# A change to a kernel

A Trainium2 kernel in raw Bass. Each change is traced through the code before it is run; then its result is given, and at the end why.

## The inputs

From the reference program:

~~~python
kernel_name = 'mk_decoder_postln_d1_seqx_r8_0944d7'
~~~

The reference program's inputs, by name, type and shape:

~~~text
x: float32 [4, 256, 256]
ctx_1024: float32 [4, 256, 128]
L0_attn_wq: float32 [256, 256]
L0_attn_bq: float32 [256]
L0_attn_wk: float32 [256, 256]
L0_attn_bk: float32 [256]
L0_attn_wv: float32 [256, 256]
L0_attn_bv: float32 [256]
L0_attn_wg: float32 [256, 256]
L0_attn_bg: float32 [256]
L0_attn_wo: float32 [256, 256]
L0_attn_bo: float32 [256]
L0_attn_gn_w: float32 [256]
L0_attn_gn_b: float32 [256]
L0_attn_gamma: float32 [16]
L0_xattn_in_proj_w: float32 [256, 128]
L0_xattn_conv_w: float32 [256, 4]
L0_xattn_conv_b: float32 [256]
L0_xattn_x_proj_w: float32 [40, 256]
L0_xattn_dt_proj_w: float32 [256, 8]
L0_xattn_dt_proj_b: float32 [256]
L0_xattn_A_log: float32 [256, 16]
L0_xattn_D: float32 [256]
L0_ffn_Wg: float32 [8, 256]
L0_ffn_W1: float32 [896, 256]
L0_ffn_W2: float32 [256, 896]
L0_ffn_W3: float32 [896, 256]
L0_ffn_A1: float32 [8, 32, 256]
L0_ffn_B1: float32 [8, 896, 32]
L0_ffn_A2: float32 [8, 32, 896]
L0_ffn_B2: float32 [8, 256, 32]
L0_ffn_A3: float32 [8, 32, 256]
L0_ffn_B3: float32 [8, 896, 32]
~~~

## The kernel

This version passes the check below. Parts that the changes do not touch are left out, as marked.

~~~python
import concourse.bass as bass
from concourse import mybir
from contextlib import ExitStack
B, S, H = 4, 256, 256
P = 128
NT, NH2 = S // P, H // P
HEADS, DH = 16, 16
GH = P // DH
DI, DS, DR, DC = 256, 16, 8, 4
# ... lines 10 to 20 stand in the diff
               ("dtb", 2), ("D", 2), ("alog", 2 * DS)):
    VEC[_n] = (_at, _at + _w)
    _at += _w
NVEC = _at
# ... lines 25 to 36 left out
PER = dict(
    x_in=16, xn_in=16, ctx_in=16, bc_out=16, b_in0=64, b_in1=64, c_in0=64, c_in1=64, y_out=16,
    gen_filled=21,
    conv_in=3, conv_step=6, conv_tanh=1, u_ready=1, dbl_ready=1, dt_parts=4, dt_exp=1, dt_log=1, dt_step=4,
    du_ready=1, decay_ready=2 * DS, drive_ready=UNITS, state_ready=UNITS, out_ready=UNITS,
    y_init=2, y_part=UNITS + 1, zT_ready=1,
# ... lines 43 to 53 stand in the diff
            KN=("kd_ready", 1), DT=("dt_parts", 4), GATE=("gate_lin", 2), KV=("kv_ready", 1))
FIRST = ("IN", "Q", "DBL", "DT", "K", "V", "KN", "GATE", "KV")
LATER = ("IN", "Q", "K", "V", "DBL", "KN", "DT", "GATE", "KV")
GEN_END = [("sc_ready", i + 1) for i in range(8)] + [("gn_step", 6), ("gn_step", 9), ("r1_ready", 1), ("zT_ready", 1)]
# ... lines 58 to 61 left out
MAIN = [(0, 0), (1, 0), (0, 1), (1, 1), (2, 0), (3, 0), (2, 1), (3, 1), (4, 0), (5, 0), (4, 1), (5, 1), (6, 0), (6, 1)]
XF = [("xl_ready", 1), ("lg_ready", 1), ("rtT_ready", 1), ("mk_ready", 1), ("mk_ready", 2), ("rw_ready", 1)] + [("q3_ready", n + 1) for n in range(len(MAIN))]
X_X2, X_LG, X_RT, X_MK, X_MD, X_RW, X_MAIN = range(7)
XF_BANK = [1, 0, 2, 0, 2, 0] + [(m + 1) % 2 for m, _ in MAIN]
SPLITS = {0: 0, 1: 2, 2: 4, 3: 6, 7: 8, 9: 10, 11: 12, 12: 14}
SCANS = [[0], [1], [2], [3, 4], [5], [6], [7], [8, 9], [10], [11, 12], [13, 14], [15], [], []]
PARTS = ((0, 0), (0, 1), (1, 0))
POOL_MASKED = (2, 3)
AM_ORDER = [0, 2, 1, 3]
LAG = 2
def decoder_layer(nc, x, xT, ctxT, vec, rows, gamma, wattn, wssm, wdt, wroute, wff, wsp, out):
# ... lines 73 to 76 left out
    AX = mybir.AxisListType
    with ExitStack() as ctx:
        def sb(name, *shape, dtype=f32):
            return ctx.enter_context(nc.sbuf_tensor(name, list(shape), dtype))
# ... lines 81 to 83 left out
        bc_dram = nc.dram_tensor("bc_dram", (B, 2 * DS, S), f32, kind="Internal").ap()
# ... lines 85 to 93 left out
        wroute_sb = sb("wroute_sb", P, 2, E)
# ... lines 95 to 103 left out
        wsplit = sb("wsplit", P, 2, len(SPLIT), 2, F, dtype=f32r)
# ... lines 105 to 111 left out
        slots8 = sb("slots8", P, E)
# ... lines 113 to 116 left out
        ctx_sb = sb("ctx_sb", P, S)
        xpad = sb("xpad", P, 2, S + DC - 1)
        cv = sb("cv", P, 2, S)
        u = sb("u", P, 2, S)
        dbl = sb("dbl", DR + 2 * DS, S)
        yT = sb("yT", P, 2, S)
        dt_abs = yT
        dt_w = sb("dt_w", P, 2, S)
        dt_ln = dt_abs
        delta = dt_w
        du = cv
        brow = sb("brow", P, 2, UN, S)
        crow = sb("crow", P, 2, UN, S)
        decay = sb("decay", P, 2, UN, S)
        ring = sb("ring", P, RING, UN, S)
        dt_pos = ring[:, 3]
        dt_e = ring[:, 1]
        cth = ring[:, 1]
        zT = yT
        xT_sb = sb("xT_sb", P, 2, S)
        xn_sb = sb("xn_sb", P, NT, H)
        q_sb = sb("q_sb", P, 2, S)
        qm = sb("qm", P, 2, 4, P)
        qd = sb("qd", P, 2, P)
        kT = sb("kT", P, 2, S)
        fth = sb("fth", P, 2, S)
        glin = fth
        gth = sb("gth", P, 2, S)
# ... lines 145 to 174 left out
        x2s = sb("x2s", P, 2, 2, S, dtype=f32r)
        lg = sb("lg", P, NT, E)
        le = sb("le", P, NT, E)
        pr = sb("pr", P, NT, E)
# ... lines 179 to 189 stand in the diff
        keep = sb("keep", P, NT, H)
# ... lines 191 to 197 stand in the diff
        am_full = tiles(0, 4).rearrange("p (k n t) -> p k n t", k=4, n=2)
# ... lines 199 to 205 stand in the diff
        xsums = [xsum[:, m] for m in range(2)]
        xsums += [sc[:, s // 2, 2 * (s % 2):2 * (s % 2) + 2].rearrange("p h i -> p (h i)") for s in range(4)]
        xsums += [qd[:].rearrange("p t i -> p (t i)")]
        r3 = keep
        st3 = sb("st3", P, NT, 6)
        ve3 = sb("ve3", P, NT)
        mv3 = sb("mv3", P, NT, 2)
        rs3 = sb("rs3", P, NT)
        yo = keep
        gen = [ps(f"gen{i}", P, 512) for i in range(2)]
        xf = [ps(f"xf{i}", P, 2, S) for i in range(2)]
        a2p = [ps(f"a2p{i}", P, 2, S) for i in range(2)]
        ret = ps("ret", P, 2, S)
        acc = ps("acc", P, 2, S)
        xf.append(acc)
        wflat = wsplit[:].rearrange("p q w t f -> p q w (t f)")
        sem = {n: ctx.enter_context(nc.semaphore(n)) for n in PER}
# ... lines 223 to 226 left out
        def need(eng, name, b, n):
            value = b * PER[name] + n
            if not (isinstance(value, int) and value == 0):
                eng.wait_ge(sem[name], value + (name in GIVEN))
# ... lines 231 to 240 left out
        def _(sp):
# ... lines 242 to 253 left out
            sp.dma_start(pow_dram, powrow.unsqueeze(1).broadcast_to([HEADS, P, 2 * P])).then_inc(sem["pow_out"], 16)
# ... lines 255 to 272 left out
            def spread(b):
# ... lines 274 to 278 left out
                for c in range(DS // UN):
                    need(sp, "drive_ready", b, max(2 * c - 2, 0))
                    sp.dma_start(brow[:, c % 2], of(bc_dram, b)[c * UN:(c + 1) * UN].partition_broadcast(P)
                                 ).then_inc(sem[f"b_in{c % 2}"], 16)
                    need(sp, "out_ready", b, max(2 * c - 2, 0))
                    sp.dma_start(crow[:, c % 2], of(bc_dram, b)[DS + c * UN:DS + (c + 1) * UN].partition_broadcast(P)
# ... lines 285 to 297 left out
            def store(fb):
                need(sp, "y_ready", fb, 2)
# ... lines 300 to 311 left out
        def _(pool):
            pc = sem["pool_const"]
            pool.memset(powrow, 0.0).then_inc(sem["pow_step"], 1)
            pool.memset(xpad[:], 0.0).then_inc(pc, 1)
            pool.memset(ident[:], 0.0).then_inc(pc, 1)
            pool.memset(headblk[:], 1.0).then_inc(pc, 1)
            pool.memset(mhalf[:], -0.5).then_inc(pc, 1)
            pool.memset(decay[:], 0.0).then_inc(pc, 1)
            pool.wait_ge(pc, 5)
            pool.affine_select(out=ident[:], in_=ident[:], compare_op=ALU.not_equal, fill=1.0, base=0,
                               pattern=[[-1, P]], channel_multiplier=1).then_inc(pc, 1)
            blk = headblk[:].rearrange("p (g r) -> p g r", r=DH)
            pool.affine_select(out=blk, in_=blk, compare_op=ALU.is_ge, fill=0.0, base=0,
                               pattern=[[-DH, GH], [0, DH]], channel_multiplier=1).then_inc(pc, 1)
            pool.memset(spread_raw, 0.0).then_inc(pc, 1)
            pool.wait_ge(pc, 8)
            pool.affine_select(out=blk, in_=blk, compare_op=ALU.is_ge, fill=0.0, base=DH - 1,
                               pattern=[[DH, GH], [0, DH]], channel_multiplier=-1).then_inc(pc, 1)
            pool.memset(vpad[:], 0.0).then_inc(pc, 1)
# ... lines 331 to 355 stand in the diff
                    cs = slice(c * BLOCK, (c + 1) * BLOCK)
                    pool.wait_ge(sem["w_high"], k + 1)
                    pool.tensor_tensor(wflat[:, 1, w, cs], raw[w % 2][:, cs], wflat[:, 0, w, cs], ALU.subtract
                                       ).then_inc(sem["w_low"], 1)
            def bias(b):
                need(pool, "q_ready", b, 2)
                if isinstance(b, int):
                    pool.wait_ge(sem["mask_in"], 48)
                    pool.wait_ge(sem["w_rows"], 16)
                pool.tensor_tensor(qd[:], q_sb[:, :, P:], qdec[:], ALU.mult).then_inc(sem["qd_ready"], 1)
                need(pool, "xn_in", b, 16)
                pool.tensor_tensor(xb[:], xn_sb[:], bo_row.unsqueeze(1).broadcast_to([P, NT, H]), ALU.add
                                   ).then_inc(sem["xb_ready"], 1)
            def root(b, src, dst, ready, n, done):
                need(pool, ready, b, n)
                pool.tensor_tensor(dst[:], src[:], mhalf[:], ALU.pow).then_inc(sem[done], 1)
            def masked(b, i):
                t, chunk, h0 = i // 4, i % 2, 4 * (i // 2 % 2)
                need(pool, "gen_filled", b, G_SC + i - 1)
                pool.tensor_tensor(qm[:, i % 2], q_sb[:, t, chunk * P:(chunk + 1) * P].unsqueeze(1).broadcast_to([P, 4, P]),
                                   headblk[:].rearrange("p (h d) -> p h d", d=DH)[:, h0:h0 + 4, 0:1].broadcast_to([P, 4, P]),
                                   ALU.mult).then_inc(sem["qm_pool"], 1)
# ... lines 378 to 391 stand in the diff
                    for i in (2, 3):
                        need(pool, "amh_ready", fb, i + 1)
                        slot = AM_ORDER[i]
                        pool.tensor_tensor(am[:, 1, slot], am_full[:, slot], am[:, 0, slot], ALU.subtract
                                           ).then_inc(sem["aml_pool"], 1)
                for n, (m, k) in enumerate(MAIN):
                    if b is not None:
                        if n == 7:
                            root(b, gvar, grs, "gn_step", 9, "gn_pow")
                        if n == 8:
                            need(pool, "ro_lin", b, 2)
                            need(pool, "gate_ready", b, 1)
# ... lines 404 to 429 stand in the diff
                                               ).then_inc(sem["xsum_ready"], 1)
                    if b is not None and n == 13:
                        root(b, ve, rs, "r2_ready", 9, "r2_pow")
# ... lines 433 to 439 stand in the diff
        def _(act):
            act.wait_ge(sem["w_vec"], 16)
            act.activation(nega[:], v_("alog").rearrange("p (j n) -> p j n", j=2), ACT.Exp).then_inc(sem["act_const"], 1)
            act.wait_ge(sem["dve_const"], 4)
            act.wait_ge(sem["pool_const"], 1)
            def decays(b, i):
                j, c = i % 2, i // 2
                if i == 0:
                    need(act, "dt_step", b, 4)
                need(act, "state_ready", b, max(i - 1, 0))
                for n in range(UN):
                    s_ = c * UN + n
                    act.activation(decay[:, i % 2, n, 1:], delta[:, j, 1:], ACT.Exp, scale=nega[:, j, s_:s_ + 1]
                                   ).then_inc(sem["decay_ready"], 1)
            def bank(b, name):
                i = G_Z if name == "Z" else order(b).index(name)
                need(act, "gen_filled", b, i + 1)
                return v3(gen[i % 2][:], S)
            def conv_input(b):
                g = bank(b, "IN")
                act.activation(xpad[:, :, DC - 1:], g, ACT.Copy).then_inc(sem["conv_in"], 1)
                for j in range(2):
                    act.activation(cv[:, j], g[:, j], ACT.Identity, bias=cbh[:, j:j + 1],
# ... lines 463 to 466 left out
            def queries(b):
                g = bank(b, "Q")
                need(act, "qd_ready", b, 0)
                for t in range(2):
                    act.activation(q_sb[:, t], g[:, t], ACT.Identity, bias=v_("bq")[:, t:t + 1]).then_inc(sem["q_ready"], 1)
            def keys(b):
                g = bank(b, "K")
                for t in range(2):
                    act.activation(kT[:, t], g[:, t], ACT.Identity, bias=v_("bk")[:, t:t + 1]).then_inc(sem["k_ready"], 1)
            def low_rank(b):
                g = bank(b, "DBL")
                need(act, "bc_out", b, 0)
                act.activation(dbl[:], g[0:DR + 2 * DS, 0], ACT.Copy).then_inc(sem["dbl_ready"], 1)
            def positive(b, g):
                for j in range(2):
                    act.activation(dt_pos[:, j], g[:, j], ACT.Relu, bias=v_("dtb")[:, j:j + 1]).then_inc(sem["dt_parts"], 1)
            def softplus(b):
                g = bank(b, "DT")
                for j in range(2):
                    act.activation(dt_abs[:, j], g[:, j], ACT.Abs, bias=v_("dtb")[:, j:j + 1]).then_inc(sem["dt_parts"], 1)
# ... lines 487 to 491 left out
                act.activation(dt_ln[:], dt_e, ACT.Ln, bias=1.0).then_inc(sem["dt_log"], 1)
                if not isinstance(b, int):
                    positive(b, g)
            def gate_linear(b):
                g = bank(b, "GATE")
                for t in range(2):
                    act.activation(glin[:, t], g[:, t], ACT.Identity, bias=bgh[:, t:t + 1], scale=0.5
# ... lines 499 to 502 left out
            def start_y(b):
                for j in range(2):
                    act.activation(yT[:, j], u[:, j], ACT.Copy, scale=v_("D")[:, j:j + 1]).then_inc(sem["y_init"], 1)
            def z_columns(b):
                g = bank(b, "Z")
                act.activation(zT[:], g, ACT.Copy, scale=0.5).then_inc(sem["zT_ready"], 1)
            def normed(b, src, dst, ready, done):
                need(act, ready, b, 1)
                for t in range(NT):
                    act.activation(dst[:, t], src[:, t], ACT.Identity, bias=nm[:, t:t + 1], scale=rs[:, t:t + 1]
                                   ).then_inc(sem[done], 1)
            def am_high(fb, which):
                for i in which:
                    need(act, "am_ready", fb, i + 1)
                    act.activation(am[:, 0, AM_ORDER[i]], am_full[:, AM_ORDER[i]], ACT.Copy).then_inc(sem["amh_ready"], 1)
            def masked(b, i):
                t, chunk = i // 4, i % 2
                need(act, "gen_filled", b, G_SC + i - 1 if i >= 2 else 0)
                if i == 0:
                    need(act, "q_ready", b, 2)
                for h in range(4):
                    row = DH * (4 * (i // 2 % 2) + h)
                    last = act.activation(qm[:, i % 2, h], q_sb[:, t, chunk * P:(chunk + 1) * P], ACT.Copy,
                                          scale=headblk[:, row:row + 1])
                last.then_inc(sem["qm_ready"], 1)
            def split_high(blocks):
                for k in blocks:
# ... lines 530 to 533 left out
                    act.activation(wflat[:, 0, w, cs], raw[w % 2][:, cs], ACT.Copy).then_inc(sem["w_high"], 1)
            def first(b):
# ... lines 536 to 541 left out
                act.wait_ge(sem["pool_const"], CONSTS)
# ... lines 543 to 546 left out
                masked(b, 0)
                masked(b, 1)
                start_y(b)
                act.activation(spreadw[:].rearrange("q i p -> q (i p)"), spread_raw, ACT.Copy).then_inc(sem["spread_const"], 1)
            def later(b, fb):
# ... lines 552 to 554 left out
                if fb is not None:
                    need(act, "xf_filled", fb, X_X2 + 1)
                    need(act, "xs_ready", fb, 0)
                    act.wait_ge(sem["w_low_b3"], PER_W)
                    act.activation(x2T, xf[XF_BANK[X_X2]][:], ACT.Copy).then_inc(sem["x2T_ready"], 1)
                    act.activation(x2s[:, 0], xf[XF_BANK[X_X2]][:], ACT.Copy).then_inc(sem["x2T_ready"], 1)
                if b is not None:
                    conv_tanh(b)
                    keys(b)
                    masked(b, 0)
                if fb is not None:
                    need(act, "rt_step", fb, 2)
                    act.activation(le[:], lg[:], ACT.Exp).then_inc(sem["lg_exp"], 1)
                if b is not None:
                    low_rank(b)
                    softplus(b)
                    masked(b, 1)
                    gate_linear(b)
                need(act, "xf_filled", fb, X_RT + 1)
                act.activation(rtT[:], xf[XF_BANK[X_RT]][0:NR, 0], ACT.Copy).then_inc(sem["rtT_ready"], 1)
                need(act, "a2_ready", fb, 0)
                for i in range(2):
                    need(act, "xf_filled", fb, X_MK + i + 1)
# ... lines 578 to 584 stand in the diff
                    decays(b, 0)
                am_high(fb, (2, 3))
                if b is not None:
                    decays(b, 1)
            def stage(b, fb):
# ... lines 590 to 593 left out
                for n in range(len(MAIN)):
                    if fb is not None:
                        need(act, "xf_filled", fb, X_MAIN + n + 1)
                        need(act, "s_ready", fb, max(n - 1, 0))
                        if n == 0 and b is not None:
                            need(act, "gate_ready", b, 1)
                        act.activation(fth[:, n % 2], xf[XF_BANK[X_MAIN + n]][:, 0], ACT.Tanh, scale=0.5
                                       ).then_inc(sem["th_ready"], 1)
                    if b is not None:
                        if n in (1, 2):
                            masked(b, 2 * n + 2)
                            masked(b, 2 * n + 3)
                        if n == 0 and fb is not None:
                            start_y(b)
                        for i in SCANS[n]:
                            if i + 2 < UNITS:
                                decays(b, i + 2)
                        if n == 7:
                            need(act, "gn_step", b, 12)
                            for t in range(2):
                                act.activation(rlin[:, t], ret[:, t], ACT.Identity, bias=gshift[:, t:t + 1],
# ... lines 615 to 628 left out
                    if fb is not None and n == 4:
                        need(act, "r3_ready", fb, 0)
                        need(act, "y_out", fb, 0)
                        act.activation(keep[:], x2[:], ACT.Copy).then_inc(sem["keep_ready"], 1)
# ... lines 633 to 637 left out
        def _(pe):
# ... lines 639 to 648 left out
            def xf_free(fb, i):
                before = [k for k in range(i) if XF_BANK[k] == XF_BANK[i]]
# ... lines 651 to 653 left out
                else:
                    need(pe, ("q3_ready", "q3_ready", "r3_ready")[XF_BANK[i]], fb, 0)
# ... lines 656 to 704 left out
            def flip_add(cols, src, first, last):
                for t in range(NT):
                    done = mm(acc[:, t, cols], src[:, t * P:(t + 1) * P], ident[:], is_transpose=True,
                              start=(first and t == 0), stop=last)
                return done
            def start_y(b, fb):
# ... lines 711 to 715 left out
                last.then_inc(sem["y_part"], 1)
            def add_states(b, i):
                need(pe, "out_ready", b, i + 1)
                j = i % 2
                for s in range(UN):
                    last = flip_add(slice(j * P, (j + 1) * P), ring[:, i % RING, s], False, i >= UNITS - 2 and s == UN - 1)
                last.then_inc(sem["y_part"], 1)
            def base(fb, n):
                m, k = MAIN[n]
# ... lines 725 to 730 left out
                for half in range(2):
                    for t in range(2):
                        for i, (wp, xp) in enumerate(PARTS):
                            mm(xf[XF_BANK[X_MAIN + n]][:, half], wsplit[:, wp, half, t, m * P:(m + 1) * P], x2s[:, xp, t],
                               start=(half == 0 and t == 0 and i == 0), stop=False)
            def hidden(fb, n, based):
                m, k = MAIN[n]
                if k == 1:
                    xf_free(fb, X_MAIN + n)
                o = xf[XF_BANK[X_MAIN + n]]
# ... lines 741 to 749 left out
                        for wp, xp in PARTS:
                            last = mm(o[:, half], wsplit[:, wp, 2 + half, t, fs_], am[:, xp, 2 * half + k, t], start=False,
                                      stop=(t == 1 and wp == 1))
# ... lines 753 to 759 stand in the diff
                    last = mm(a2p[k][:, t], A2[:, m, t * P:(t + 1) * P], xs[:, n % 4], start=(m == 0 and t == 0),
                              stop=(m == FM - 1))
                last.then_inc(sem["xs_used"], 1)
            def down(fb, m):
                need(pe, "xsum_ready", fb, m + 1)
                for t in range(NT):
# ... lines 766 to 772 stand in the diff
                t, chunk = i // 4, i % 2
                gen_free(b, G_SC + i)
                if i == 0:
                    need(pe, "k_ready", b, 2)
                if i in POOL_MASKED:
                    need(pe, "qm_pool", b, POOL_MASKED.index(i) + 1)
                else:
                    need(pe, "qm_ready", b, i + 1 - sum(k < i for k in POOL_MASKED))
# ... lines 781 to 815 left out
            def first(b):
# ... lines 817 to 826 left out
                pe.wait_ge(sem["pool_const"], CONSTS)
# ... lines 828 to 830 left out
            def later(b, fb):
# ... lines 832 to 837 left out
                o = xf[XF_BANK[X_X2]]
# ... lines 839 to 847 left out
                for t in range(NT):
                    for k in range(2):
                        last = mm(xf[XF_BANK[X_LG]][:, 0, t * E:(t + 1) * E], x2T[:, k, t * P:(t + 1) * P], wroute_sb[:, k],
# ... lines 851 to 857 left out
                need(pe, "a2_ready", fb, 0)
                expert_inputs(0, A1)
                if b is not None:
                    step_size(b)
                expert_inputs(1, A3)
                if b is not None:
# ... lines 864 to 870 stand in the diff
                if b is not None:
                    chunk_state(b)
                need(pe, "rtT_ready", fb, 1)
# ... lines 874 to 877 left out
                spread_rows(fb, X_RW)
# ... lines 879 to 882 left out
            def stage(b, fb):
# ... lines 884 to 887 left out
                for n in range(len(MAIN)):
                    if fb is not None:
                        if n == len(MAIN) - 1:
# ... lines 891 to 896 left out
                    if fb is not None and n >= LAG:
                        shrink(fb, n - LAG + (n == len(MAIN) - 1))
                    if b is not None:
                        if n == len(MAIN) - 1:
                            token_z(b)
                        if fb is not None:
                            if n == 0:
                                start_y(b, fb)
                            else:
                                for i in SCANS[n - 1]:
# ... lines 907 to 920 left out
                        if fb is None:
                            if n == 0:
                                start_y(b, fb)
                            for i in SCANS[n]:
# ... lines 925 to 933 left out
                if fb is not None:
                    if b is not None:
                        need(pe, "r2_ready", b, 2)
                    else:
                        need(pe, "r3_ready", fb, 0)
                    for m in range(FM - 1):
                        down(fb, m)
                    shrink(fb, len(MAIN) - 1)
                    down(fb, FM - 1)
                    need(pe, "a2_ready", fb, 3)
                    for t in range(NT):
                        for k in range(2):
                            last = mm(acc[:, t], a2m[:, 0, k, t * P:(t + 1) * P], B2[:, k], start=False, stop=(k == 1))
                    last.then_inc(sem["down_done"], 1)
            batches(pe, stage)
        @block.vector
        def _(dve):
# ... lines 951 to 957 left out
            while known < P:
                dve.wait_ge(sem["pow_step"], 2 + known.bit_length() - 1)
                dve.tensor_scalar(powrow[:, one + 1 + known:one + 1 + 2 * known], powrow[:, one + 1:one + 1 + known],
                                  powrow[:, one + known:one + known + 1], None, ALU.mult).then_inc(sem["pow_step"], 1)
                known *= 2
            dve.wait_ge(sem["w_vec"], 16)
            dve.tensor_scalar(bgh[:], v_("bg"), 0.5, None, ALU.mult).then_inc(dc, 1)
            dve.tensor_scalar(cwh[:].rearrange("p j k -> p (j k)"), v_("cw"), 0.5, None, ALU.mult).then_inc(dc, 1)
            dve.tensor_scalar(cbh[:], v_("cb"), 0.5, None, ALU.mult).then_inc(dc, 1)
            dve.wait_ge(sem["act_const"], 1)
            dve.tensor_scalar(nega[:], nega[:], -1.0, None, ALU.mult).then_inc(dc, 1)
# ... lines 969 to 974 left out
            def conv(b):
                need(dve, "conv_in", b, 3)
                for k in range(DC - 1):
                    for j in range(2):
# ... lines 979 to 981 left out
                        dve.scalar_tensor_tensor(cv[:, j], xpad[:, j, k:k + S], cwh[:, j, k:k + 1], cv[:, j],
                                                 ALU.mult, ALU.add).then_inc(sem["conv_step"], 1)
                need(dve, "conv_tanh", b, 1)
                dve.scalar_tensor_tensor(u[:], cth, 1.0, cv[:], ALU.add, ALU.mult).then_inc(sem["u_ready"], 1)
            def token_values(b):
                g = bank(b, "V", H)
                pairs = lambda ap: ap.rearrange("p (w a d) -> p w a d", a=2, d=DH)
                for t in range(NT):
                    for p_ in range(2):
                        dve.tensor_tensor(pairs(vpad[:, t, p_])[:, :, p_], pairs(g[:, t])[:, :, p_],
                                          pairs(bv_row)[:, :, p_], ALU.add).then_inc(sem["v_ready"], 1)
            def token_keys(b):
                g = bank(b, "KN", H)
                heads = lambda ap: ap.rearrange("p (h d) -> p h d", d=DH)
                dve.tensor_tensor(heads(kd), heads(g[:, 0]), dmask[:, :, P - 1:P].broadcast_to([P, HEADS, DH]), ALU.mult
                                  ).then_inc(sem["kd_ready"], 1)
            def step_size(b):
                need(dve, "dt_exp", b, 1)
                dve.tensor_scalar(dt_w[:], dt_e, 1.0, -1.0, ALU.add, ALU.add).then_inc(sem["dt_step"], 1)
                need(dve, "dt_step", b, 1)
                dve.tensor_tensor(dt_w[:], dt_e, dt_w[:], ALU.subtract).then_inc(sem["dt_step"], 1)
                need(dve, "dt_step", b, 2)
                need(dve, "dt_log", b, 1)
                dve.tensor_tensor(dt_w[:], dt_w[:], dt_ln[:], ALU.add).then_inc(sem["dt_step"], 1)
# ... lines 1006 to 1011 stand in the diff
                                  ).then_inc(sem["kv_ready"], 1)
# ... lines 1013 to 1018 stand in the diff
                need(dve, "drive_ready", b, i + 1)
                unit = flat(ring[:, i % RING])
                dve.tensor_tensor_scan(unit, flat(decay[:, i % 2]), unit, 0.0,
                                       ALU.mult, ALU.add).then_inc(sem["state_ready"], 1)
            def times_c(b, i):
# ... lines 1024 to 1027 left out
                unit = ring[:, i % RING]
                dve.tensor_tensor(unit, unit, crow[:, c % 2], ALU.mult).then_inc(sem["out_ready"], 1)
            def decayed(b, i):
# ... lines 1031 to 1033 left out
                dve.tensor_tensor(sc[:, i % 2], gen[(G_SC + i) % 2][:].rearrange("p (h i) -> p h i", h=4),
                                  dmask[:, h0:h0 + 4], ALU.mult).then_inc(sem["sc_ready"], 1)
            def masked_inputs(fb, which):
                for i in which:
                    slot = AM_ORDER[i]
                    need(dve, "mk_ready", fb, slot % 2 + 1)
                    dve.tensor_tensor(am_full[:, slot], a2p[slot // 2][:], mkT[:, slot % 2], ALU.mult
                                      ).then_inc(sem["am_ready"], 1)
            def norm_stats(b, src, st_, mv_, ve_, ready, n):
                need(dve, ready, b, n)
                for t in range(NT):
                    dve.bn_stats(st_[:, t], src[:, t]).then_inc(sem[ready], 1)
                need(dve, ready, b, n + 2)
                dve.memset(ve_[:], EPS).then_inc(sem[ready], 1)
                for t in range(NT):
                    dve.bn_aggr(mv_[:, t], st_[:, t]).then_inc(sem[ready], 1)
                need(dve, ready, b, n + 5)
                dve.tensor_tensor(ve_[:], mv_[:, :, 1], ve_[:], ALU.add).then_inc(sem[ready], 1)
            def norm_shift(b, mv_, rs_, nm_, pow_, done):
                need(dve, pow_, b, 1)
                dve.scalar_tensor_tensor(nm_[:], mv_[:, :, 0], -1.0, rs_[:], ALU.mult, ALU.mult).then_inc(sem[done], 1)
            def norm_apply(b, src, mv_, rs_, dst, pow_, done):
                need(dve, pow_, b, 1)
                for t in range(NT):
                    dve.tensor_scalar(dst[:, t], src[:, t], mv_[:, t, 0:1], rs_[:, t:t + 1], ALU.subtract, ALU.mult
                                      ).then_inc(sem[done], 1)
            def first(b):
# ... lines 1061 to 1063 left out
                dve.wait_ge(sem["pool_const"], CONSTS)
                token_values(b)
            def later(b, fb):
# ... lines 1067 to 1070 left out
                dve.tensor_tensor(x2s[:, 1], xf[XF_BANK[X_X2]][:], x2s[:, 0], ALU.subtract).then_inc(sem["xl_ready"], 1)
# ... lines 1072 to 1081 left out
                for i in range(2):
                    need(dve, "amh_ready", fb, i + 1)
                    slot = AM_ORDER[i]
                    dve.tensor_tensor(am[:, 1, slot], am_full[:, slot], am[:, 0, slot], ALU.subtract
# ... lines 1086 to 1089 left out
            def split_low(blocks):
                for k in blocks:
# ... lines 1092 to 1094 left out
                    dve.tensor_tensor(wflat[:, 1, w, cs], raw[w % 2][:, cs], wflat[:, 0, w, cs], ALU.subtract
                                      ).then_inc(sem["w_low_b3"], 1)
            def stage(b, fb):
                if fb is None:
                    first(b)
                else:
                    later(b, fb)
# ... lines 1102 to 1107 stand in the diff
                        token_keys(b)
                        times_c(b, 0)
                        chunk_state(b)
# ... lines 1111 to 1113 left out
                    if units and not last and not (n == 0 and fb is None):
                        times_c(b, units[0])
                    if n == 0 and fb is None:
                        gate_silu(b)
                    if fb is not None:
                        o = xf[XF_BANK[X_MAIN + n]]
                        need(dve, "th_ready", fb, n + 1)
                        dve.scalar_tensor_tensor(fs[:, n % 2], fth[:, n % 2], 1.0, o[:, 0], ALU.add, ALU.mult
# ... lines 1122 to 1135 stand in the diff
                        if n == 4:
                            need(dve, "av_done", b, 8)
                            for t in range(2):
# ... lines 1139 to 1143 left out
                        if n == 5:
                            need(dve, "gen_filled", b, G_MEAN + 1)
                            dve.tensor_tensor(gavg[:], gen[G_MEAN % 2][:, 0:4].rearrange("p (t s) -> p t s", t=2), geps[:],
                                              ALU.add).then_inc(sem["gn_step"], 1)
                            need(dve, "gn_step", b, 6)
                            dve.tensor_tensor(gdev[:], gmv[:, :, 0], gavg[:, :, 0], ALU.subtract).then_inc(sem["gn_step"], 1)
                            need(dve, "gn_step", b, 7)
                            dve.tensor_tensor(gsq[:], gdev[:], gdev[:], ALU.mult).then_inc(sem["gn_step"], 1)
                        if n == 6:
                            need(dve, "gen_filled", b, G_VAR + 1)
                            dve.tensor_tensor(gvar[:], gen[G_VAR % 2][:, 0:2], gavg[:, :, 1], ALU.add).then_inc(sem["gn_step"], 1)
                        if n == 7:
                            need(dve, "gn_pow", b, 1)
                            dve.tensor_tensor(gscale[:], grs[:], v_("gnw"), ALU.mult).then_inc(sem["gn_step"], 1)
                            need(dve, "gn_step", b, 10)
                            dve.tensor_tensor(gms[:], gscale[:], gavg[:, :, 0], ALU.mult).then_inc(sem["gn_step"], 1)
                            need(dve, "gn_step", b, 11)
                            dve.tensor_tensor(gshift[:], v_("gnb"), gms[:], ALU.subtract).then_inc(sem["gn_step"], 1)
                        if n == 10:
# ... lines 1163 to 1165 left out
                            dve.tensor_tensor(r1[:], g, xb[:], ALU.add).then_inc(sem["r1_ready"], 1)
                            norm_stats(b, r1, st, mv, ve, "r1_ready", 1)
                        if n == 11 and fb is None:
                            split_low(range(2 * PER_W, 3 * PER_W - 2))
                        if n == 12:
                            need(dve, "z_tanh", b, 1)
                            dve.scalar_tensor_tensor(zs[:], zth[:], 1.0, x1[:], ALU.add, ALU.mult).then_inc(sem["r2_ready"], 1)
                            if fb is None:
                                split_low(range(3 * PER_W - 2, 3 * PER_W))
                        if n == 13:
                            need(dve, "y_part", b, UNITS + 1)
                            need(dve, "zT_ready", b, 1)
                            dve.tensor_tensor(r2[:], acc[:], zT[:], ALU.mult).then_inc(sem["r2_ready"], 1)
                            need(dve, "r2_ready", b, 2)
                            dve.tensor_tensor(r2[:], r2[:], x1[:], ALU.add).then_inc(sem["r2_ready"], 1)
                            if fb is not None:
                                second_input(fb, 0)
                            norm_stats(b, r2, st, mv, ve, "r2_ready", 3)
                    elif n == 13:
                        second_input(fb, 0)
                if fb is not None:
                    second_input(fb, 1)
                    need(dve, "a2_ready", fb, 2)
                    dve.tensor_tensor(a2m[:, 0], a2m[:, 0], a2m[:, 1], ALU.add).then_inc(sem["a2_ready"], 1)
                if b is not None:
                    norm_shift(b, mv, rs, nm, "r2_pow", "r2_shift")
# ... lines 1192 to 1199 stand in the diff
                need(dve, "mk1_ready", fb, 1)
                dve.tensor_tensor(a2m[:, k], a2p[k][:], mkT[:, k], ALU.mult).then_inc(sem["a2_ready"], 1)
            def route(b, part_):
                step = [2 * part_]
                def did(ins):
                    step[0] += 1
                    ins.then_inc(sem["rt_step"], 1)
                    need(dve, "rt_step", b, step[0])
                wide = lambda ap: ap.unsqueeze(2).broadcast_to([P, NT, E])
                if part_ == 0:
                    need(dve, "xf_filled", b, X_LG + 1)
                    dve.tensor_copy(lg[:], xf[XF_BANK[X_LG]][:, 0, 0:NT * E].rearrange("p (t e) -> p t e", t=NT)
                                    ).then_inc(sem["lg_ready"], 1)
                    need(dve, "lg_ready", b, 1)
                    did(dve.tensor_reduce(t1[:], lg[:], AX.X, ALU.max))
# ... lines 1215 to 1239 stand in the diff
    import concourse.bacc as bacc
    from concourse import mybir
    from concourse.bass_utils import run_bass_kernel_spmd
# ... lines 1243 to 1253 left out
    lora = lambda m: m.transpose(0, 2, 1).reshape(E * R, -1)
# ... lines 1255 to 1257 left out
    arrays = {
        "x": x.reshape(B, NT, P, H).transpose(0, 2, 1, 3),
        "xT": x.transpose(0, 2, 1).reshape(B, 2, P, S).transpose(0, 2, 1, 3),
# ... lines 1261 to 1267 left out
    args = [nc.dram_tensor(k, v.shape, mybir.dt.from_np(v.dtype), kind="ExternalInput").ap() for k, v in arrays.items()]
# ... lines 1269 to 1271 left out
    return got.transpose(0, 2, 1, 3).reshape(B, S, H)
~~~

## The check

Each version is built for the chip and then run in the instruction-level simulator with its race detector on. The run must end, and the outputs must be finite and agree with the reference within bounds. A version can fail by a data race, a semaphore race, a deadlock, NaN or inf, wrong values, a read of memory that it has not written, or a refusal by the build. The simulator fills memory that was never written with NaN and refuses most reads of bytes that still belong to an earlier tile.

## Change 1, to the kernel above

~~~diff
--- before.py
+++ after.py
@@ -10,11 +10,11 @@
 E, R, F = 8, 32, 896
 FM = F // P
 EPS = 1e-5
-NR = 2 * E + 4
+NR = 2 * E + 2
 UN = 2
 UNITS = 2 * DS // UN
 RING = 4
-CONSTS = 20 + E
+CONSTS = 18 + E
 VEC = {}
 _at = 0
 for _n, _w in (("bq", 2), ("bk", 2), ("bg", 2), ("gnw", 2), ("gnb", 2), ("cw", 2 * DC), ("cb", 2),
@@ -43,11 +43,11 @@
     q_ready=2, qm_ready=6, qm_pool=2, qd_ready=1, k_ready=2, gate_lin=2, gate_tanh=1, gate_ready=1, v_ready=4, kd_ready=1,
     kv_ready=1, sc_ready=8, av_done=8, gn_step=12, gn_pow=1, ro_lin=2, ro_ready=1, xb_ready=1,
     r1_ready=7, r1_pow=1, r1_shift=1, r2_shift=1, x1_ready=2, z_tanh=1, r2_ready=9, r2_pow=1, x2_ready=2, x2T_ready=2,
-    lg_ready=1, lg_exp=1, rt_step=24,
+    lg_ready=1, lg_exp=1, rt_step=22,
     xf_filled=20, a_filled=2, rtT_ready=1, mk_ready=2, rw_ready=1, keep_ready=1, mk1_ready=1,
     xl_ready=1, am_ready=4, amh_ready=4, aml_ready=2, aml_pool=2,
-    th_ready=14, s_ready=14, q3_ready=14, xs_ready=14, xsum_ready=7, xs_used=14,
-    a2_ready=3, down_done=1, r3_ready=7, r3_pow=1, y_ready=2,
+    th_ready=14, s_ready=14, q3_ready=14, xs_ready=7, xsum_ready=7, xs_used=14,
+    a2_ready=3, down_done=1, r3_ready=8, r3_pow=1, y_ready=2,
 )
 GIVEN = ("xs_used", "xsum_ready", "r3_ready", "a2_ready", "xs_ready", "s_ready", "q3_ready", "y_out")
 READ = dict(IN=("conv_in", 3), Q=("q_ready", 2), K=("k_ready", 2), V=("v_ready", 4), DBL=("dbl_ready", 1),
@@ -179,11 +179,12 @@
         eq = sb("eq", P, NT, E)
         mk1 = sb("mk1", P, NT, E)
         rt = sb("rt", P, NT, NR)
-        mk0, md, rwh, rwl = rt[:, :, 0:E], rt[:, :, E:2 * E], rt[:, :, 2 * E:2 * E + 2], rt[:, :, 2 * E + 2:]
-        rw = sb("rw", P, NT, 2)
-        rwr = sb("rwr", P, NT, 2, dtype=f32r)
+        mk0, md, ratio_high, ratio_low = rt[:, :, 0:E], rt[:, :, E:2 * E], rt[:, :, 2 * E], rt[:, :, 2 * E + 1]
+        share = sb("share", P, NT)
+        ratio = sb("ratio", P, NT)
+        ratio_r = sb("ratio_r", P, NT, dtype=f32r)
         rtT = sb("rtT", NR, S, dtype=f32r)
-        spreadw = sb("spreadw", NR, 6, P, dtype=f32r)
+        spreadw = sb("spreadw", NR, 5, P, dtype=f32r)
         t1 = sb("t1", P, NT)
         t2 = sb("t2", P, NT)
         top = sb("top", P, NT, 2)
@@ -191,7 +192,7 @@
         powrow = keep[0:HEADS, 0]
         work = sb("work", P, 14 * S)
         raw = [work[:, i * 2 * F:(i + 1) * 2 * F] for i in range(2)]
-        spread_raw = work[0:NR, 4 * 2 * S:4 * 2 * S + 6 * P]
+        spread_raw = work[0:NR, 4 * 2 * S:4 * 2 * S + 5 * P]
         tiles = lambda i, n: work[:, 2 * S * i:2 * S * (i + n)]
         xs = tiles(0, 2).rearrange("p (n t) -> p n t", n=4)
         a2m = tiles(2, 2).rearrange("p (k n t) -> p k n t", k=2, n=2)
@@ -199,7 +200,7 @@
         mkT = tiles(4, 2).rearrange("p (k n t) -> p k n t", k=2, n=2)
         fq = tiles(6, 1).rearrange("p (n t) -> p n t", n=2)
         x2T = fq
-        rwT = sb("rwT", P, 2, S)
+        ratioT = sb("ratioT", P, S)
         am = sb("am", P, 2, 4, 2, S, dtype=f32r)
         fs = fth
         xsum = sb("xsum", P, 2, S)
@@ -331,25 +332,15 @@
             pool.memset(geps[:], 0.0).then_inc(pc, 1)
             for e_ in range(E):
                 pool.memset(slots8[:, e_:e_ + 1], float(E - e_)).then_inc(pc, 1)
-            for i in range(8):
-                view = spread_raw[:, min(i, 2 + i % 2 + 2) * P:(min(i, 2 + i % 2 + 2) + 1) * P].rearrange("q (e r) -> q e r", r=R)
+            for i in range(6):
+                view = spread_raw[:, min(i, 4) * P:(min(i, 4) + 1) * P].rearrange("q (e r) -> q e r", r=R)
                 step, base = (-1, -(E * (i // 2) + 4 * (i % 2))) if i < 4 else (0, -(2 * E + i - 4))
-                if i == 6:
-                    pool.wait_ge(pc, 17 + E)
+                if i == 5:
+                    pool.wait_ge(pc, 16 + E)
                 pool.affine_select(out=view, in_=view, compare_op=ALU.not_equal, fill=1.0, base=base,
                                    pattern=[[step, 4], [0, R]], channel_multiplier=1).then_inc(pc, 1)
-            pool.wait_ge(pc, 19 + E)
+            pool.wait_ge(pc, 17 + E)
             pool.tensor_scalar_mul(headavg[:], headblk[:], 1.0 / DH).then_inc(pc, 1)
-            def drive_unit(b, i):
-                j, c = i % 2, i // 2
-                if i == 0:
-                    need(pool, "du_ready", b, 1)
-                if j == 0:
-                    need(pool, f"b_in{c % 2}", b, 16 * (c // 2 + 1))
-                if i >= RING:
-                    need(pool, "y_part", b, i - RING + 2)
-                pool.tensor_tensor(ring[:, i % RING], du[:, j].unsqueeze(1).broadcast_to([P, UN, S]),
-                                   brow[:, c % 2], ALU.mult).then_inc(sem["drive_ready"], 1)
             def split_low(blocks):
                 for k in blocks:
                     w, c = SPLIT_ORDER[k] // PER_W, SPLIT_ORDER[k] % PER_W
@@ -378,14 +369,9 @@
             def stage(b, fb):
                 if b is not None and not isinstance(b, int):
                     bias(b)
-                if b is not None:
-                    need(pool, "dt_step", b, 4)
-                    pool.tensor_tensor(du[:], delta[:], u[:], ALU.mult).then_inc(sem["du_ready"], 1)
-                    drive_unit(b, 0)
-                    drive_unit(b, 1)
-                    if fb is not None:
-                        for i in POOL_MASKED:
-                            masked(b, i)
+                if b is not None and fb is not None:
+                    for i in POOL_MASKED:
+                        masked(b, i)
                 if fb is not None:
                     need(pool, "am_ready", fb, 4)
                     pool.tensor_tensor(mkT[:, 1], mkT[:, 0], mkT[:, 1], ALU.add).then_inc(sem["mk1_ready"], 1)
@@ -404,26 +390,22 @@
                             pool.tensor_tensor(ro[:], rlin[:], gate[:], ALU.mult).then_inc(sem["ro_ready"], 1)
                         if n == 11:
                             root(b, ve, rs, "r1_ready", 7, "r1_pow")
-                        for i in SCANS[n]:
-                            if i + 2 < UNITS:
-                                drive_unit(b, i + 2)
-                            if n == 0 and fb is None:
-                                bias(b)
-                                for k_ in POOL_MASKED:
-                                    masked(b, k_)
+                        if n == 0 and fb is None:
+                            bias(b)
+                            for k_ in POOL_MASKED:
+                                masked(b, k_)
                         if fb is None and n - 1 in SPLITS and SPLITS[n - 1] < 2 * PER_W:
                             split_low(range(SPLITS[n - 1], SPLITS[n - 1] + 2))
                     if fb is not None:
-                        need(pool, "q3_ready", fb, n + 1)
-                        if n == 0:
-                            need(pool, "rw_ready", fb, 1)
-                        need(pool, "xs_used", fb, max(n - 3, 0))
-                        need(pool, "xsum_ready", fb, MAIN[n - 4][0] + 1 if n >= 4 else 0)
-                        pool.tensor_tensor(xs[:, n % 4], fq[:, n % 2], rwT[:, k], ALU.mult).then_inc(sem["xs_ready"], 1)
-                    if fb is not None:
                         if k == 1:
+                            if m == 0:
+                                need(pool, "rw_ready", fb, 1)
+                            need(pool, "q3_ready", fb, n + 1)
+                            need(pool, "xs_used", fb, max(n - 3, 0))
+                            need(pool, "xsum_ready", fb, MAIN[n - 4][0] + 1 if n >= 4 else 0)
+                            pool.tensor_tensor(xs[:, n % 4], fq[:, m % 2], ratioT[:], ALU.mult).then_inc(sem["xs_ready"], 1)
                             first = MAIN.index((m, 0))
-                            need(pool, "xs_ready", fb, n + 1)
+                            need(pool, "xs_ready", fb, m + 1)
                             if b is not None and m == 2:
                                 need(pool, "av_done", b, 8)
                             pool.tensor_tensor(xsums[m], xs[:, first % 4], xs[:, n % 4], ALU.add
@@ -433,7 +415,7 @@
                         if fb is None:
                             split_low(range(3 * PER_W, BLOCKS))
                 if fb is not None:
-                    root(fb, ve3, rs3, "r3_ready", 7, "r3_pow")
+                    root(fb, ve3, rs3, "r3_ready", 8, "r3_pow")
             pool.wait_ge(pc, CONSTS)
             batches(pool, stage)
         @block.scalar
@@ -578,7 +560,7 @@
                     act.activation(mkT[:, i], xf[XF_BANK[X_MK + i]][:], ACT.Copy).then_inc(sem["mk_ready"], 1)
                 need(act, "xf_filled", fb, X_RW + 1)
                 need(act, "xs_ready", fb, 0)
-                act.activation(rwT[:], xf[XF_BANK[X_RW]][:], ACT.Copy).then_inc(sem["rw_ready"], 1)
+                act.activation(ratioT[:], xf[XF_BANK[X_RW]][:, 0], ACT.Copy).then_inc(sem["rw_ready"], 1)
                 am_high(fb, (0, 1))
                 if b is not None:
                     gate_tanh(b)
@@ -753,7 +735,10 @@
                 last.then_inc(sem["xf_filled"], 1)
             def shrink(fb, n):
                 m, k = MAIN[n]
-                need(pe, "xs_ready", fb, n + 1)
+                if k == 0:
+                    need(pe, "q3_ready", fb, n + 1)
+                else:
+                    need(pe, "xs_ready", fb, m + 1)
                 if n == 0:
                     need(pe, "am_ready", fb, 4)
                 for t in range(2):
@@ -766,7 +751,7 @@
                     mm(acc[:, t], xsums[m][:, t * P:(t + 1) * P], W2[:, m], start=(m == 0 and t == 0), stop=False)
             def spread_rows(fb, i):
                 xf_free(fb, i)
-                for t in range(2):
+                for t in range(1 if i == X_RW else 2):
                     last = mm(xf[XF_BANK[i]][:, t], spreadw[:, 2 * (i - X_MK) + t], rtT[:], start=True, stop=True)
                 last.then_inc(sem["xf_filled"], 1)
             def scores(b, i):
@@ -864,7 +849,7 @@
                     project(b, "GATE", wg)
                 base(fb, 0)
                 xf_free(fb, X_RT)
-                need(pe, "rt_step", fb, 24)
+                need(pe, "rt_step", fb, 22)
                 for n in range(NT):
                     last = mm(xf[XF_BANK[X_RT]][0:NR, 0, n * P:(n + 1) * P], rt[:, n], ident[:], start=True, stop=True)
                 last.then_inc(sem["xf_filled"], 1)
@@ -1006,6 +991,8 @@
                 need(dve, "dt_step", b, 3)
                 need(dve, "dt_parts", b, 4)
                 dve.tensor_tensor(delta[:], dt_w[:], dt_pos[:], ALU.add).then_inc(sem["dt_step"], 1)
+                need(dve, "dt_step", b, 4)
+                dve.tensor_tensor(du[:], delta[:], u[:], ALU.mult).then_inc(sem["du_ready"], 1)
             def chunk_state(b):
                 g = bank(b, "KV", P)
                 dve.tensor_tensor(kv[:], g[:, 0:2], headblk[:].unsqueeze(1).broadcast_to([P, 2, P]), ALU.mult
@@ -1013,6 +1000,16 @@
             def gate_silu(b):
                 need(dve, "gate_tanh", b, 1)
                 dve.scalar_tensor_tensor(gate[:], gth[:], 1.0, glin[:], ALU.add, ALU.mult).then_inc(sem["gate_ready"], 1)
+            def drive(b, i):
+                j, c = i % 2, i // 2
+                if i == 0:
+                    need(dve, "du_ready", b, 1)
+                if j == 0:
+                    need(dve, f"b_in{c % 2}", b, 16 * (c // 2 + 1))
+                if i >= RING:
+                    need(dve, "y_part", b, i - RING + 2)
+                dve.tensor_tensor(ring[:, i % RING], du[:, j].unsqueeze(1).broadcast_to([P, UN, S]),
+                                  brow[:, c % 2], ALU.mult).then_inc(sem["drive_ready"], 1)
             def scan(b, i):
                 flat = lambda ap: ap.rearrange("p n t -> p (n t)")
                 need(dve, "decay_ready", b, UN * (i + 1))
@@ -1102,6 +1099,7 @@
                 for n in range(len(MAIN)):
                     units = SCANS[n] if b is not None else []
                     if units:
+                        drive(b, units[0])
                         scan(b, units[0])
                     if n == 0 and fb is None:
                         dve.wait_ge(sem["mask_in"], 48)
@@ -1122,14 +1120,22 @@
                                                  ).then_inc(sem["s_ready"], 1)
                     if fb is not None:
                         need(dve, "s_ready", fb, n + 1)
-                        need(dve, "xs_ready", fb, max(n - 1, 0))
-                        dve.tensor_tensor(fq[:, n % 2], fs[:, n % 2], o[:, 1], ALU.mult).then_inc(sem["q3_ready"], 1)
+                        m, k = MAIN[n]
+                        if k == 0:
+                            need(dve, "xs_used", fb, max(n - 3, 0))
+                            need(dve, "xsum_ready", fb, MAIN[n - 4][0] + 1 if n >= 4 else 0)
+                            product = xs[:, n % 4]
+                        else:
+                            need(dve, "xs_ready", fb, max(m - 1, 0))
+                            product = fq[:, m % 2]
+                        dve.tensor_tensor(product, fs[:, n % 2], o[:, 1], ALU.mult).then_inc(sem["q3_ready"], 1)
                     if units and last:
                         norm_shift(b, mv, rs, nm, "r1_pow", "r1_shift")
                         times_c(b, units[0])
                     if b is not None and n < 4:
                         decayed(b, 2 * n + 1)
                     for i in units[1:]:
+                        drive(b, i)
                         scan(b, i)
                         times_c(b, i)
                     if b is not None:
@@ -1192,8 +1198,10 @@
                 if fb is not None:
                     need(dve, "down_done", fb, 1)
                     need(dve, "keep_ready", fb, 1)
-                    dve.tensor_tensor(r3[:], acc[:], keep[:], ALU.add).then_inc(sem["r3_ready"], 1)
-                    norm_stats(fb, r3, st3, mv3, ve3, "r3_ready", 1)
+                    for t in range(NT):
+                        dve.scalar_tensor_tensor(r3[:, t], acc[:, t], share[:, t:t + 1], keep[:, t], ALU.mult, ALU.add
+                                                 ).then_inc(sem["r3_ready"], 1)
+                    norm_stats(fb, r3, st3, mv3, ve3, "r3_ready", 2)
                     norm_apply(fb, r3, mv3, rs3, yo, "r3_pow", "y_ready")
             def second_input(fb, k):
                 need(dve, "xs_used", fb, len(MAIN) - 1 + k)
@@ -1215,25 +1223,24 @@
                     did(dve.tensor_tensor(lg[:], lg[:], wide(t1[:]), ALU.subtract))
                 if part_ == 1:
                     need(dve, "lg_exp", b, 1)
-                    did(dve.tensor_reduce(t1[:], le[:], AX.X, ALU.add))
-                    did(dve.reciprocal(t2[:], t1[:]))
-                    did(dve.tensor_tensor(pr[:], le[:], wide(t2[:]), ALU.mult))
                     for k in range(2):
-                        did(dve.tensor_reduce(top[:, :, k], pr[:], AX.X, ALU.max))
-                        did(dve.tensor_tensor(eq[:], pr[:], wide(top[:, :, k]), ALU.is_equal))
+                        odds = (le, pr)[k][:]
+                        did(dve.tensor_reduce(top[:, :, k], odds, AX.X, ALU.max))
+                        did(dve.tensor_tensor(eq[:], odds, wide(top[:, :, k]), ALU.is_equal))
                         did(dve.tensor_tensor(eq[:], eq[:], slots8[:].unsqueeze(1).broadcast_to([P, NT, E]), ALU.mult))
                         did(dve.tensor_reduce(t1[:], eq[:], AX.X, ALU.max))
                         did(dve.tensor_tensor((mk0, mk1[:])[k], eq[:], wide(t1[:]), ALU.is_equal))
                         if k == 0:
-                            did(dve.scalar_tensor_tensor(pr[:], mk0, -4.0, pr[:], ALU.mult, ALU.add))
+                            did(dve.scalar_tensor_tensor(pr[:], mk0, -4.0, le[:], ALU.mult, ALU.add))
                     did(dve.tensor_tensor(md, mk1[:], mk0, ALU.subtract))
                     did(dve.tensor_tensor(t1[:], top[:, :, 0], top[:, :, 1], ALU.add))
                     did(dve.reciprocal(t2[:], t1[:]))
-                    for k in range(2):
-                        did(dve.scalar_tensor_tensor(rw[:, :, k], top[:, :, k], 0.5, t2[:], ALU.mult, ALU.mult))
-                    did(dve.tensor_copy(rwr[:], rw[:]))
-                    did(dve.tensor_copy(rwh, rwr[:]))
-                    did(dve.tensor_tensor(rwl, rw[:], rwr[:], ALU.subtract))
+                    did(dve.scalar_tensor_tensor(share[:], top[:, :, 0], 0.5, t2[:], ALU.mult, ALU.mult))
+                    did(dve.reciprocal(t2[:], top[:, :, 0]))
+                    did(dve.tensor_tensor(ratio[:], top[:, :, 1], t2[:], ALU.mult))
+                    did(dve.tensor_copy(ratio_r[:], ratio[:]))
+                    did(dve.tensor_copy(ratio_high, ratio_r[:]))
+                    did(dve.tensor_tensor(ratio_low, ratio[:], ratio_r[:], ALU.subtract))
             batches(dve, stage)
 def kernel(**inputs):
     import numpy as np
~~~

### Trace

1. Hunks in order.
   - `NR` 68→18 (2E+4=20 → 2E+2=18 with E=8), `CONSTS` 28→26.
   - `PER`: `rt_step` 24→22, `xs_ready` 14→7, `r3_ready` 7→8.
   - Buffers: `rw`, `rwr`, `rwT` become `share`, `ratio`, `ratio_r`, `ratioT`; `spreadw` and `spread_raw` have 5 slots.
   - Pool: six affine selects; `drive_unit` and the `du` product leave; `xs` multiplied only for k=1; root waits `r3_ready` 8.
   - Act: `ratioT` copied from half 0.
   - PE: `shrink` waits `q3_ready` or `xs_ready`; `spread_rows` makes one product for `X_RW`.
   - DVE: `du`, `drive`, direct k=0 writes of `xs`, `r3` scaled by `share`, shorter `route`.

   The `NR` figure above is corrected: the old value was 20, not 68.

2. Constants. The old last wait was 19+E after eight selects, so 11+E increments precede the loop. Six selects give 17+E, the new wait, and `headavg` makes 18+E = `CONSTS`. Selects 4 and 5 share slot `min(i, 4)`=4, filling rows 16 and 17; `pool.wait_ge(pc, 16 + E)` before i=5 equals 11+E+5, so select 4 has landed. Rows 16 and 17 are `ratio_high` and `ratio_low` in `rt`. The indices `2 * (i - X_MK) + t` are 0,1 for MK, 2,3 for MD and 4 for RW with t=0 only. All five slots exist.

3. Router. Part 0 makes 2 steps. Part 1 makes 5+1+5=11, then md, t1, reciprocal, share, reciprocal, ratio, ratio_r, high, low: 9. The total is 22, as PE waits. Is `pr` read unwritten? For k=0 `odds` is `le`; `pr` is written by `mk0*-4+le` before k=1, and `did` waits after each step. Since `le` is exp of logits minus the maximum, it is at most 1, so −4 excludes the first pick. Dropping the softmax divisor leaves order and ratios alone.

4. Values. The old weights were 0.5·top_k/(top0+top1). Now `share` is the k=0 weight, and `share*ratio` is the k=1 weight. k=0 goes into `xs` unscaled; k=1 is multiplied by `ratioT`. `xsums` and the `a2p` path are both linear in `xs`, both end in `acc`, and `keep` is added outside the scale. The factor is per token and `acc[:, t]` has tokens on partitions, so `share[:, t:t+1]` is the correct pointer scalar. One PSUM input only: legal.

5. `r3_ready`: 2 products, 2 stats, memset, 2 aggregates, add = 8. `norm_stats(..., 2)` waits 2, 4, 7; Pool waits 8. Printed cross-batch waits use n=0, thus all 8. Is `share` overwritten before its read? The next `route` comes on DVE in the next stage, after the waits in `norm_stats`.

6. `xs` slots. k=0 trips are n=0,1,4,5,8,9,12, slots 0,1,0,1,0,1,0 (DVE). k=1 trips are n=2,3,6,7,10,11,13, slots 2,3,2,3,2,3,1 (Pool).
   - n=4: `xs_used` 1 means shrink 0 read slot 0, and `xsum_ready` 1 means Pool has summed m=0.
   - n=9: `xs_used` 6 and `xsum_ready` 4 cover slot 1, last used at n=5.
   - n=12: 9 and 5 cover n=8.
   - n=13: Pool waits `q3_ready` 14, `xs_used` 10, `xsum_ready` 6, so the DVE write of n=9 and its readers are finished.
   - Next batch, n=0 and 1: count 0 plus the given increment means all 14 and all 7.

7. Question: `xs` aliases `am_full`, so can DVE now overwrite an operand that Act or Pool still reads? Slots 0 and 1 of `xs` are columns 0–511, exactly `am_full` slot 0. Its readers are Act's `am_high` i=0 and DVE's subtract i=0. DVE waits `need(dve, "amh_ready", fb, i + 1)` before that subtract, which precedes the stage loop. Pool reads `am_full` slots 1 and 3, outside these columns. Slot 1's columns, 512–1023, are written as `xs` only by Pool, after its wait for `amh_ready` and its own reads of slot 1. DVE also already wrote columns 0–511 through `masked_inputs`, so the raw-weight alias is not newly met.

8. `fq` uses `m % 2`. At n=6 (m=2) DVE waits `xs_ready` 1: Pool has read m=0. At n=11 (m=5) it waits 4, covering m=3; at n=13 (m=6) 5, covering m=4. m=0 and 1 wait for the whole previous batch. Pool waits `q3_ready` n+1, then `xs_ready` m+1 before adding its own output; both `xs` operands are thereby complete. Act's `x2T` and `ratioT` writes wait `xs_ready` fb 0, now 7 per batch, and the last Pool product is the seventh.

9. `shrink`: k=0 takes `q3_ready` n+1, incremented by the DVE write itself; k=1 takes `xs_ready` m+1. Pool produces m in order 0 to 6, so the counts match.

10. Deadlock through the new DVE waits? DVE n=4 needs shrink 0 (PE trip 2) and Pool trip 2, fed by `q3_ready` 3. DVE n=8 needs shrink 4 (PE trip 6) and Pool trip 6, whose `av_done` 8 DVE already awaited at n=4. DVE n=9 needs Pool trip 7, whose root needs `gn_step` 9 from DVE n=6. DVE n=12 needs shrink 8 (PE trip 10) and Pool trip 10; Pool trip 8 needs `ro_lin`, which follows `gn_step` 12 from DVE n=7. PE's printed `add_states` before trip 10 needs unit 10, finished on DVE at n=8. Every edge points to earlier work; PE's lines 907–920 are left out.

11. Drive on DVE. `du` waits `dt_step` 4; `drive(0)` waits `du_ready` and `b_in0` 16. A load for c=2 waits `drive_ready` 2, for c=4 6; these are met before drives 4 and 8. Drive 4 (n=3) waits `y_part` 2: start plus state 0, PE trip 1 with fb present. Drive 15 (n=11) waits 13, state 11, PE trip 10. The scan directly behind each drive already depended on the same product, so no new cycle arises. Ring slots 0–3 have no `y_part` wait, but DVE awaited `UNITS + 1` for r2 in the preceding stage. `scan` waits `drive_ready` i+1, so no stale read.

12. Aliases `dt_e` (ring 1) and `dt_pos` (ring 3): DVE consumes both before `dt_step` 4, and Act's Ln read is covered by `dt_log`. `du` = `cv`: Act's tanh read is covered by `conv_tanh` before `u`. DVE reading `u` is safe, since the DT product passed through PE from `u`. The Trainium skill's VectorE page warns that the DRAIN alone does not make a same-engine read-after-write safe; the added dependent steps have semaphore waits.

13. Waits removed with Pool's block: `masked` still waits `gen_filled`, and `bias` still waits `q_ready`. For fb None, `SCANS[0]` had one unit, so `bias` ran once there and does now. After its use as `xsums[6]`, `qd` is rewritten only after Pool's `r3_ready` root, itself after `down_done`.

14. Nothing found fails. The riskiest access is DVE's `product = xs[:, n % 4]` over `am_full` and slots read by PE and Pool; `amh_ready`, `s_ready`, `xs_used` and `xsum_ready` close it. The remaining doubt is in omitted lines that may name the renumbered semaphores. The forecast is a pass.

Verdict before the run: it passes the check (chance of passing: 88 in 100).

### Result

The version passed the check.

## Why change 1 passed

A near version failed with a data race:

~~~text
RaceCondition: Single-core race (core 0)
READ(rt) without proper synchronization with prior op WRITE(rt) which is DVE instruction #158, but this READ is only synchronized with DVE instructions through #157.
Prior Instruction I-3021 : DVE TensorTensor wait:S[rt_step]>=R[DVE_tmp_3018] out=[dt.float32@rt_set+17:[[36, 128], [18, 2]]] in=[dt.float32@ratio_set:[[2, 128], [1, 2]], dt.float32r@ratio_r_set:[[2, 128], [1, 2]]] op=AluOpType.subtract  update:S[rt_step]++1
[cut]
~~~

From that version to this one:

~~~diff
--- before.py
+++ after.py
@@ -44,5 +44,5 @@
     kv_ready=1, sc_ready=8, av_done=8, gn_step=12, gn_pow=1, ro_lin=2, ro_ready=1, xb_ready=1,
     r1_ready=7, r1_pow=1, r1_shift=1, r2_shift=1, x1_ready=2, z_tanh=1, r2_ready=9, r2_pow=1, x2_ready=2, x2T_ready=2,
-    lg_ready=1, lg_exp=1, rt_step=21,
+    lg_ready=1, lg_exp=1, rt_step=22,
     xf_filled=20, a_filled=2, rtT_ready=1, mk_ready=2, rw_ready=1, keep_ready=1, mk1_ready=1,
     xl_ready=1, am_ready=4, amh_ready=4, aml_ready=2, aml_pool=2,
@@ -850,5 +850,5 @@
                 base(fb, 0)
                 xf_free(fb, X_RT)
-                need(pe, "rt_step", fb, 21)
+                need(pe, "rt_step", fb, 22)
                 for n in range(NT):
                     last = mm(xf[XF_BANK[X_RT]][0:NR, 0, n * P:(n + 1) * P], rt[:, n], ident[:], start=True, stop=True)
~~~

The easiest place to break is the handshake between the router on DVE and the product on PE that reads `rt`. The code decides it: `PER["rt_step"]` and PE's wait must both equal the number of `did` calls. Part 0 makes 2. Part 1 makes 6 for k=0, 5 for k=1 and 9 after the loop, which is 20. The total is 22, matching `rt_step=22` and `need(pe, "rt_step", fb, 22)`. The last increment belongs to `did(dve.tensor_tensor(ratio_low, ratio[:], ratio_r[:], ALU.subtract))`.

The near version had 21 in both places. Its message names a DVE subtract writing `rt_set+17`, which is column 2E+1, `ratio_low`. The reader was synchronized only through DVE #157, one short of #158. The reader is likely PE's `mm(..., rt[:, n], ident[:], ...)`, since the part of the message shown here does not print it. A wait for 21 is met once `ratio_high` is written, so nothing orders the read against the final subtract.

With 21 as the multiplier, waits of later batches would also start too low; that is not run. Of the other new accesses, DVE's direct writes into `xs` are held by `xs_used`, `xsum_ready`, `s_ready` and the earlier `amh_ready` waits.

On a chip. No chip run of this version is shown, and a pass in the simulator leaves that open.

The trace in hindsight. The forecast was right. Step 3 decided it: 2+11+9=22, "as PE waits", which is the very count the near version missed. One slip: step 1 wrote "`NR` 68→18"; the old value is 2·8+4=20, and the step corrected it itself. The other numbers recount correctly: `CONSTS` 26, eight `r3_ready` steps, `xs` slots 0,1,0,1,0,1,0 and 2,3,2,3,2,3,1, and the `y_part` waits 2 and 13. Step 10 rested partly on left-out PE lines 907–920, and step 14 left a doubt about omitted users of the renumbered semaphores; the pass settles both for the simulator.

To carry over. When a chain of counted steps is shortened, recount every increment, match the per-batch total to that count, and match the consumer's wait to the last write the consumer reads.
